# A change to a kernel

A Trainium2 kernel in raw Bass. Each change is traced through the code before it is run; then its result is given, and at the end why.

## The inputs

From the reference program:

~~~python
kernel_name = 'mk_xattn_ffn_d2_seqx_r8_d1ad93'
~~~

The reference program's inputs, by name, type and shape:

~~~text
x: float32 [4, 256, 256]
ctx_1024: float32 [4, 256, 128]
mask_BxS2_bf1: bool [4, 256]
L0_xattn_in_proj_w: float32 [256, 128]
L0_xattn_conv_w: float32 [256, 4]
L0_xattn_conv_b: float32 [256]
L0_xattn_x_proj_w: float32 [40, 256]
L0_xattn_dt_proj_w: float32 [256, 8]
L0_xattn_dt_proj_b: float32 [256]
L0_xattn_A_log: float32 [256, 16]
L0_xattn_D: float32 [256]
L0_ffn_gate_w: float32 [32, 256]
L0_ffn_w_gate_proj: float32 [32, 96, 256]
L0_ffn_w_up_proj: float32 [32, 96, 256]
L0_ffn_w_down_proj: float32 [32, 256, 96]
L1_xattn_Wq: float32 [256, 2048]
L1_xattn_Wk: float32 [128, 1024]
L1_xattn_Wv: float32 [128, 1024]
L1_xattn_Wo: float32 [2048, 256]
L1_ffn_centroids: float32 [16, 256]
L1_ffn_gate_bias: float32 [16]
L1_ffn_wg_s: float32 [256, 256]
L1_ffn_wu_s: float32 [256, 256]
L1_ffn_wd_s: float32 [256, 256]
L1_ffn_wg: float32 [16, 256, 128]
L1_ffn_wu: float32 [16, 256, 128]
L1_ffn_wd: float32 [16, 128, 256]
~~~

## The kernel

This version passes the check below. Parts that the changes do not touch are left out, as marked.

~~~python
from contextlib import ExitStack
import concourse.bass as bass
from concourse import mybir
F32 = mybir.dt.float32
F32R = mybir.dt.float32r
U8 = mybir.dt.uint8
ALU = mybir.AluOpType
ACT = mybir.ActivationFunctionType
AX_X = mybir.AxisListType.X
P = 128
BATCHES, SEQ, WIDTH = 4, 256, 256
TOKENS = BATCHES * SEQ
CHUNKS = TOKENS // P
HALVES = 2
HT = TOKENS // HALVES
HC = CHUNKS // HALVES
HB = BATCHES // HALVES
WH = WIDTH // P
# ... lines 19 to 22 left out
E1, I1, TOP1 = 16, 128, 2
# ... lines 24 to 28 left out
HEADS, KV_HEADS, HD = 16, 8, 128
GROUP = HEADS // KV_HEADS
# ... lines 31 to 47 left out
BLOCKS = HT * TOP1 // P + E1 - 1
PAIRS = (BLOCKS + 1) // 2
ROUNDS = HALVES * PAIRS
# ... lines 51 to 59 left out
        self.engine, self.sem, self.passed = engine, sem, {}
    def wait_ge(self, name, count):
        if count > self.passed.get(name, 0):
            self.engine.wait_ge(self.sem(name), count)
            self.passed[name] = count
# ... lines 65 to 76 left out
def build(nc, x, ctx_t, key_mask, in_proj_t, ssm_small, x_proj_t, dt_proj_t, gate_t, centroids_t, gate_bias,
          ffn0_w, attn_proj_w, attn_out_w, ffn1_w, out):
    stack = ExitStack()
    with stack:
        sem = Signals(nc, stack)
        top, region_of = [(nc.sbuf_base + 63) // 64 * 64], {}
        def place(name, shape, dtype=F32):
            size = 1
            for n in shape[1:]:
                size *= n
            size *= 1 if dtype == U8 else 4
            t = nc.alloc_sbuf_tensor_at(name, shape, dtype, offset=top[0])
            region_of[name] = top[0]
            top[0] += (size + 31) // 32 * 32
            return t
        def split_pair(name, shape):
            return (place(name + "_hi", shape, F32R), place(name + "_lo", shape, F32R))
        identity = place("identity", [P, P])
        x_tok = place("x_tok", [P, CHUNKS, WIDTH])
# ... lines 96 to 114 left out
        x_norm = place("x_norm", [P, HC, WIDTH])
# ... lines 116 to 119 left out
        logits = place("logits", [P, HC, E0])
# ... lines 121 to 124 left out
        route_t = place("route_t", [E0, HT])
# ... lines 126 to 131 left out
        top[0] = region_of["hidden0_hi"]
        fold_raw = [place(f"fold_raw{i}", [P, PIECE + WO_PIECE]) for i in range(2)]
        assert top[0] <= region_of["route_bc0"]
        top[0] = region_of["route_bc0"]
        fold_t = [place(f"fold_t{i}", [P, PIECE]) for i in range(2)]
        assert top[0] <= end
        top[0] = region_of["w2_hi"]
        fold_sb = [place(f"fold_sb{i}", [P, 2 * WO_PIECE]) for i in range(2)]
        assert top[0] <= region_of["gated0"]
        top[0] = region_of["gated0"]
# ... lines 142 to 144 left out
        top[0] = region_of["hidden2_lo"]
# ... lines 146 to 155 left out
        top[0] = end
# ... lines 157 to 169 left out
        for i, parts in enumerate((("u_sb", "delta"), ("delta_u", "z_gate"))):
            pair = []
# ... lines 172 to 176 left out
        top[0] = shared_region
        ctx_hi = place("ctx_hi", [P, TOKENS], F32R)
        ctx_lo = place("ctx_lo", [P, TOKENS], F32R)
        mask_bias = place("mask_bias", [P, BATCHES, SEQ])
# ... lines 181 to 188 left out
        attention_end = top[0]
        top[0] = region_of["gated0"]
        q_split = [split_pair(f"q_t{i}", [P, HT]) for i in range(4)]
        assert top[0] <= shared_region
        top[0] = (nc.sbuf_usable_end - 4 * E1 * PIECE) // 32 * 32
        assert top[0] >= attention_end
        experts = place("experts", [P, E1 * 3, WIDTH])
        experts_end = top[0]
        top[0] = region_of["xt_whole"]
# ... lines 198 to 203 left out
        weight_of = [place(f"weight_of{h}", [P, TOP1, HC]) for h in range(HALVES)]
        ends = place("ends", [P, TOP1 + 1, HC])
        slot_of_token = [place(f"slot_of_token{h}", [P, TOP1, HC], I32) for h in range(HALVES)]
        blocks_of = place("blocks_of", [P, E1])
        base_of = place("base_of", [P, E1])
        numbers = place("numbers", [P, BLOCKS])
        compared = place("compared", [P, 8, E1])
# ... lines 211 to 225 stand in the diff
        bank = [banks[:, i, :] for i in range(8)]
        decay_bank = [banks[:, 2 + EH * i:2 + EH * (i + 1), :] for i in range(2)]
        bc_dram = nc.dram_tensor("bc_scratch", (2 * DS, TOKENS), F32).ap()
        fold_dram = nc.dram_tensor("fold_scratch", (KV_HEADS, P, 2 * WO_PIECE), F32).ap()
        route_dram = [nc.dram_tensor(f"route_scratch{h}", (E0, HT), F32).ap() for h in range(HALVES)]
        slots_dram = [nc.dram_tensor(f"slots_scratch{h}", (BLOCKS * P, WIDTH), F32).ap() for h in range(HALVES)]
# ... lines 232 to 241 left out
        GROUPS, HEAD_UNITS = len(groups), len(heads)
        units0 = [(c, h) for h in range(HALVES) for c in range(FFN0_CHUNKS)]
        units1 = [(c, h) for h in range(HALVES) for c in range(SHARED_CHUNKS)]
        U0, U1 = len(units0), len(units1)
        units = [(0, c, h) for c, h in units0] + [(1, c, h) for c, h in units1]
        routed = [layer == 0 for layer, c, _ in units]
# ... lines 248 to 292 left out
        def half_and_pair(r):
            return divmod(r, PAIRS)
        def blocks_in(r):
            return min(2, BLOCKS - 2 * (r % PAIRS))
        def rows_of(dram, r):
# ... lines 298 to 304 stand in the diff
            return min(u for u, (n, _, h) in enumerate(units) if (n, h) == (layer, half))
        def ffn0_segments(c):
# ... lines 307 to 321 left out
        def half_of(k):
            return k % 2
# ... lines 324 to 351 left out
        def _(e):
            at = Waits(e, sem)
            held, misc_taken = {}, [0]
            def take(b, freed):
                if b in held:
                    at.wait_ge(*held[b])
                held[b] = freed
                return bank[b]
            def misc(key, freed, ring=(0, 1)):
                b = bank_of[key] = ring[misc_taken[0] % 2]
                misc_taken[0] += 1
                return take(b, freed)
# ... lines 364 to 421 left out
            def turn_x(k, w, ring=(0, 1)):
                at.wait_ge("x_norm", k - 1)
                ps = misc(("xt", k, w), ("xt_lo", 2 * (k - 2) + w + 1), ring)
                for j in range(HC):
                    last = e.transpose(ps[:, j * P:(j + 1) * P], x_norm[:, j, w * P:(w + 1) * P], identity[:, :])
                last.then_inc(sem("x_turn"), 1)
            def route_logits_whole():
                at.wait_ge("xt_whole", WH)
                at.wait_ge("ld_late", 64)
                ps = misc(("logits", 0), ("route_t", 1), (2, 3))
# ... lines 432 to 443 stand in the diff
                last.then_inc(sem("logits"), 1)
            def turn_logits(k, ring=(0, 1)):
                r = router_of(k)
                n = E0 if r < 2 else E1
                at.wait_ge("route_t", r + 1)
                freed = ("logits_kept", r + 1) if r < 2 else ("affinity", r - 1)
                ps = misc(("logits_t", r), freed, ring)
                for j in range(HC):
                    last = e.transpose(ps[:, j * n:(j + 1) * n], route_t[0:n, j * P:(j + 1) * P], identity[0:n, 0:n])
                last.then_inc(sem("logits_turn"), 1)
            def turn_route(k, ring=(0, 1)):
                r = router_of(k)
                n = E0 if r < 2 else E1
                at.wait_ge("route_w", r + 1)
                ps = misc(("route", r), ("route_rows", r + 1), ring)
                for j in range(HC):
                    last = e.transpose(ps[0:n, j * P:(j + 1) * P], route_w[:, j, 0:n], identity[:, :])
                last.then_inc(sem("route_turn"), 1)
            def gate_up_whole(u):
                w = w_whole[u % WHOLE_SLOTS]
                at.wait_ge(f"ld_whole{u % WHOLE_SLOTS}", 16 * (u // WHOLE_SLOTS + 1))
                at.wait_ge("xt_whole", WH)
# ... lines 466 to 472 left out
            def down_whole(u):
# ... lines 474 to 481 left out
                last.then_inc(sem("down"), 1)
            def gate_up(u):
# ... lines 484 to 498 left out
            def down(u):
# ... lines 500 to 513 left out
                last.then_inc(sem("down"), 1)
            def spread_route(u):
                at.wait_ge("route_rows", 1)
                at.wait_ge("consts", 7)
# ... lines 518 to 528 stand in the diff
                    e.matmul(ps[:, j * E1:HC * E1], every[:, :], flat[:, 0:(HC - j) * E1], start=False, stop=False)
                for j in range(HC):
                    last = e.matmul(ps[:, HC * E1:(HC + 1) * E1], every[:, :], sel[:, j, :], start=False,
                                    stop=j == HC - 1)
                last.then_inc(sem("places"), 1)
            def transition(k, step, ring=(0, 1)):
# ... lines 535 to 550 stand in the diff
                at.wait_ge(f"ld_fold{g % 2}", 32 * (g // 2 + 1))
                for k, (b, n) in enumerate(zip(fold_banks(2 * g), (4, 2))):
                    ps = take(b, ("fold_t", 2 * g + k + 1))
# ... lines 554 to 629 left out
            def project(g, q):
# ... lines 631 to 642 left out
            def scores(i):
# ... lines 644 to 654 left out
                last.then_inc(sem("scores"), 1)
            def turn_probs(i):
                at.wait_ge("normed", i + 1)
                ps = take(6, ("probs_t_lo", i + 1))
                for s in range(2):
                    for r in range(2):
                        last = e.transpose(ps[:, s * SEQ + r * P:s * SEQ + (r + 1) * P],
                                           probs[i % 3][:, r, s * P:(s + 1) * P], identity[:, :])
                last.then_inc(sem("probs_turn"), 1)
            def head_output(i):
                half, kv, q, b = heads[i]
                g, j = i // (GROUP * HB), i // HB
                at.wait_ge("ctx_tok_lo", HALVES)
                at.wait_ge("probs_t_lo", i + 1)
                p_hi, p_lo = probs_t[i % 2]
                ps = take(7, ("head_lo", j + 1)) if b == 0 else bank[7]
                for s in range(2):
                    t = (half * HB + b) * (SEQ // P) + s
                    last = product3(e, ps[:, b * SEQ:(b + 1) * SEQ], ctx_tok_hi[:, t, :], ctx_tok_lo[:, t, :],
                                    p_hi[:, s, :], p_lo[:, s, :], s == 0, s == 1)
                last.then_inc(sem("head"), 1)
            def project_out(i):
# ... lines 677 to 684 left out
                first, final = (kv, q) == (0, 0), (kv, q) == (KV_HEADS - 1, GROUP - 1)
                for w in range(WH):
                    ps = take(2 + w, (f"acc_copy{w}", 6 + half - 3)) if first else bank[2 + w]
# ... lines 688 to 693 stand in the diff
                if i < HEAD_UNITS:
                    scores(i)
                if 0 <= i - 2 < HEAD_UNITS:
                    turn_probs(i - 2)
                if 0 <= i - 3 < HEAD_UNITS:
                    head_output(i - 3)
                if 0 <= i - 4 < HEAD_UNITS:
                    project_out(i - 4)
                if i < HEAD_UNITS and i % HB == 0:
                    project(i // (GROUP * HB) + 1, i // HB % GROUP)
                if 3 <= i <= 8:
                    transition(5, i - 2, (2, 3))
# ... lines 706 to 788 stand in the diff
            transition(9, 2, (4, 5))
        @block.scalar
        def _(e):
            at = Waits(e, sem)
            def copy(out, source, name):
                e.activation(out, source, ACT.Copy).then_inc(sem(name), 1)
# ... lines 795 to 898 left out
                last.then_inc(sem("x_norm"), 1)
            def transition(k, step):
                if step == 0:
                    copy_acc(k)
                if step == 4 and k in SCALAR_NORMS:
                    normalise_x(k)
                if step in (5, 6):
                    round_x(k, step - 5)
                if step == 7:
                    move_logits(k)
                if step == 8:
                    if router_of(k) < 2:
                        raise_route(k)
                    else:
                        find_affinity(k)
            def activate_gate(u):
                at.wait_ge("gate", u + 1)
                if u >= 2:
                    at.wait_ge("mul", muls[u - 2])
                    at.wait_ge("hid", u - 1)
                e.activation(gated[u % 2][:, :], bank[4 + 2 * (u % 2)][:, :], ACT.Silu).then_inc(sem("silu"), 1)
            def round_hidden(u):
                if whole(u):
                    return
                at.wait_ge("hid", u + 1)
                at.wait_ge("down", u - 2)
                copy(hidden_split[u % 3][0][:, :], bank[5 + 2 * (u % 2)][:, :], "hid_hi")
# ... lines 926 to 1016 left out
            def round_projected(g, q):
                if g < GROUPS:
                    j = GROUP * g + q
                    at.wait_ge("q", j + 1)
                    at.wait_ge("scores", HB * (j - 3))
# ... lines 1022 to 1026 left out
            def round_head(i):
                if heads[i][3] == HB - 1:
# ... lines 1029 to 1031 left out
                    copy(head_out[j % 2][0][:, :], bank[7][:, :], "head_hi")
            def soften(i):
                at.wait_ge("masked", 2 * i + 2)
                at.wait_ge("probs_turn", i - 2)
                for r in range(2):
# ... lines 1037 to 1042 stand in the diff
            for i in range(HEAD_UNITS + 4):
                if 0 <= i - 2 < HEAD_UNITS:
                    round_probs(i - 2)
                if i < HEAD_UNITS:
# ... lines 1047 to 1049 left out
                if i < HEAD_UNITS and i % HB == 0:
                    round_projected(i // (GROUP * HB) + 1, i // HB % GROUP)
                if i in split_in_attention:
                    round_weights(split_in_attention[i])
                if 3 <= i <= 8:
# ... lines 1055 to 1095 stand in the diff
            at = Waits(e, sem)
            own = Chain(at, "vector_chain")
# ... lines 1098 to 1117 left out
            def find_variance(h):
                own.settle()
                for j in range(HC):
                    own.step(e.bn_aggr(mean_var[h][:, j, :], stats[h][:, j, :]))
                own.settle()
                e.tensor_scalar(rstd[h][:, :], mean_var[h][:, :, 1], LN_EPS, None, ALU.add).then_inc(sem("var"), 1)
            def normalise_x(k):
# ... lines 1125 to 1128 left out
                if k == 7:
                    at.wait_ge("scattered0", 16 * TOP1 * HC)
# ... lines 1131 to 1133 left out
                last.then_inc(sem("x_norm"), 1)
# ... lines 1135 to 1287 left out
                                       op0=ALU.mult, op1=ALU.add).then_inc(sem("base"), 1)
# ... lines 1289 to 1292 left out
            def find_slots(k):
# ... lines 1294 to 1299 left out
                e.tensor_scalar(slot_of_token[h][:, :, :], ends[:, 0:TOP1, :], -1.0, None,
                                ALU.add).then_inc(sem("slot_of"), 1)
            def find_expert_of(k):
# ... lines 1303 to 1312 left out
                e.tensor_scalar(expert_of[h][:, :], begun[:, :], -1.0, None, ALU.add).then_inc(sem("expert_of"), 1)
            def find_weights(k):
                h = half_of(k)
                own.settle()
                at.wait_ge("route_w", router_of(k) + 1)
                for m in range(TOP1):
                    own.step(e.tensor_tensor(chosen[:, :, :], place_of[:, :, :],
                                             ends[:, m, :].unsqueeze(2).broadcast_to([P, HC, E1]), ALU.is_equal))
                    own.settle()
                    own.step(e.tensor_tensor(chosen[:, :, :], chosen[:, :, :], route_w[:, :, 0:E1], ALU.mult))
                    own.settle()
                    own.step(e.tensor_reduce(weight_of[h][:, m, :], chosen[:, :, :], AX_X, ALU.add))
                    own.settle()
            def move_route(k):
# ... lines 1327 to 1329 left out
                e.tensor_copy(route_t[0:n, :], bank[bank_of["route", r]][0:n, :]).then_inc(sem("route_rows"), 1)
            def copy_acc(k):
                at.wait_ge(*finished(k))
                at.wait_ge("acc_turn", 2 * (k - 4))
                e.tensor_copy(acc_sb[:, 1, :], bank[acc_banks(k)[1]][:, :]).then_inc(sem("acc_copy1"), 1)
            def add_acc(k, pair):
                at.wait_ge("acc_turn", 2 * (k - 4) + pair + 1)
                add_to_x(half_of(k) * HC + 2 * pair, bank_of["acc", k, pair], "added", 2 * (k - 4) + pair + 1)
                if k < 8:
                    for l in range(2):
                        chunk_stats(half_of(k), 2 * pair + l)
            def transition(k, step):
# ... lines 1342 to 1358 left out
                if step == 12:
                    count_blocks(k)
# ... lines 1361 to 1367 stand in the diff
                g, h = gated[u % 2][:, :], bank[5 + 2 * (u % 2)][:, :]
                if whole(u):
                    e.tensor_tensor(h, g, h, ALU.mult).then_inc(sem("mul"), 1)
# ... lines 1371 to 1375 left out
                    at.wait_ge("down", u - 2)
                    e.tensor_tensor(hidden_whole[u % 3][:, :], h, route_bc[route_slot[u]][:, :],
                                    ALU.mult).then_inc(sem("hid"), 1)
                elif routed[u]:
                    e.tensor_tensor(h, g, h, ALU.mult).then_inc(sem("mul"), 1)
                    at.wait_ge("mul", muls[u])
                    at.wait_ge(f"ld_route{route_slot[u]}", route_landed[u])
                    e.tensor_tensor(h, h, route_bc[route_slot[u]][:, :], ALU.mult).then_inc(sem("hid"), 1)
                else:
                    e.scalar_tensor_tensor(out=h, in0=g, scalar=SHARED_RATIO, in1=h, op0=ALU.mult,
                                           op1=ALU.mult).then_inc(sem("hid"), 1)
            def rest_hidden(u):
                if whole(u):
                    return
                hi, lo = hidden_split[u % 3]
                at.wait_ge("hid_hi", nth_pair(u))
                split_rest(lo[:, :], bank[5 + 2 * (u % 2)][:, :], hi[:, :], "hid_lo")
# ... lines 1393 to 1401 left out
            e.tensor_scalar(decay[:, :, :], decay[:, :, :], -1.0, None, ALU.mult).then_inc(sem("decay_neg"), 1)
# ... lines 1403 to 1449 left out
                                    ALU.mult).then_inc(sem("mask_bias"), 1)
                    e.tensor_reduce(any_valid[:, :], mask_u8[:, :, :], AX_X, ALU.max).then_inc(sem("mask_bias"), 1)
# ... lines 1452 to 1482 left out
            def mask_scores(i):
                half, kv, q, b = heads[i]
                at.wait_ge("scores", i + 1)
                at.wait_ge("mask_bias", 1)
# ... lines 1487 to 1495 left out
            def rest_head(i):
                if heads[i][3] == HB - 1:
                    j = i // HB
# ... lines 1499 to 1504 stand in the diff
            for i in range(HEAD_UNITS + 4):
                if i < HEAD_UNITS:
                    mask_scores(i)
                if 0 <= i - 2 < HEAD_UNITS:
# ... lines 1509 to 1511 left out
                if 0 <= i - 3 < HEAD_UNITS:
                    rest_head(i - 3)
                if i < HEAD_UNITS and i % HB == 0:
                    rest_projected(i // (GROUP * HB) + 1, i // HB % GROUP)
                if 3 <= i <= 8:
# ... lines 1517 to 1592 stand in the diff
            own = Chain(at, "gpsimd_chain")
# ... lines 1594 to 1605 left out
            e.memset(identity[:, :], 0.0).then_inc(sem("consts"), 1)
# ... lines 1607 to 1626 left out
            def scan_drive(h, n):
# ... lines 1628 to 1633 left out
                e.tensor_tensor(drive[i % 2][:, :, :], delta_u[:, h, :, :],
                                b_rows[i % 3][:, :].unsqueeze(1).broadcast_to([P, EH, HT]),
                                ALU.mult).then_inc(sem("drive"), 1)
# ... lines 1637 to 1646 left out
            def make_sort_consts():
# ... lines 1648 to 1652 left out
                e.affine_select(out=earlier[:, :], in_=earlier[:, :], compare_op=ALU.is_ge, fill=0.0, base=-1,
# ... lines 1654 to 1668 stand in the diff
                at.wait_ge("routed", h * HC * TOP1)
                for m in range(TOP1):
                    for j in range(HC):
                        e.indirect_dma_start(
                            back[m * HC + j][:, :], None, outs_dram[h],
                            bass.IndirectOffsetOnAxis(slot_of_token[h][:, m, j:j + 1], 0)
                        ).then_inc(sem(f"back{m}"), 16)
            for u in range(U0):
# ... lines 1677 to 1683 left out
                if u == U0 - 8:
                    at.wait_ge("ctx_hi", 1)
# ... lines 1686 to 1689 left out
            def normalise(i):
                half, kv, q, b = heads[i]
                t = half * HB + b
                at.wait_ge("mask_bias", 2)
# ... lines 1694 to 1697 left out
                e.tensor_tensor(probs[i % 3][:, :, :], probs[i % 3][:, :, :],
                                row_scale[i % 3][:, :].unsqueeze(2).broadcast_to([P, 2, SEQ]),
                                ALU.mult).then_inc(sem("normed"), 1)
            for i in range(HEAD_UNITS + 4):
                if i < HEAD_UNITS:
# ... lines 1703 to 1705 left out
                if i == 5:
# ... lines 1707 to 1716 stand in the diff
        def _(e):
# ... lines 1718 to 1720 left out
            def fetch(p):
                if p >= PIECES:
                    return
                if p < WHOLE:
                    at.wait_ge("down", p - WHOLE_SLOTS + 1)
# ... lines 1726 to 1780 left out
            def store_out(k, pair):
                t = half_of(k) * HC + 2 * pair
                at.wait_ge("added", 2 * (k - 4) + pair + 1)
                at.wait_ge("routed", (k - 8) * TOP1 * HC + HC + 2 * pair + 2)
                e.dma_start(out_dram[:, t:t + 2, :], x_tok[:, t:t + 2, :]).then_inc(sem("out_stored"), 16)
# ... lines 1786 to 1845 left out
            def clear_slots(h):
                at.wait_ge("sort_consts", 1)
                e.dma_start(slots_dram[h].rearrange("(b p) w -> p b w", p=P),
                            nothing[:, :].unsqueeze(1).broadcast_to([P, BLOCKS, WIDTH])).then_inc(sem("cleared"), 16)
            def load_expert(x):
                at.wait_ge("y_added", 2 * HALVES)
                load(experts[:, 3 * x:3 * x + 3, :].rearrange("p k n -> p (k n)"), ffn1_w[SHARED_CHUNKS + x], "ld_experts")
# ... lines 1853 to 1859 stand in the diff
            def store_slots(r):
                if not 0 <= r < ROUNDS:
                    return
                at.wait_ge("slots_out", r + 1)
                e.dma_start(rows_of(outs_dram, r),
                            slots_out[r % 3][:, 0:blocks_in(r), :]).then_inc(sem(f"outs_stored{r % 3}"), 16)
# ... lines 1866 to 1873 left out
                    load_expert(EXPERT_LOADS[i])
# ... lines 1875 to 1886 stand in the diff
            at.wait_ge("route_stored", 16 * HALVES)
# ... lines 1888 to 1937 left out
~~~

## The check

Each version is built for the chip and then run in the instruction-level simulator with its race detector on. The run must end, and the outputs must be finite and agree with the reference within bounds. A version can fail by a data race, a semaphore race, a deadlock, NaN or inf, wrong values, a read of memory that it has not written, or a refusal by the build. The simulator fills memory that was never written with NaN and refuses most reads of bytes that still belong to an earlier tile.

## Change 1, to the kernel above

~~~diff
--- before.py
+++ after.py
@@ -211,15 +211,19 @@
         begun = place("begun", [P, BLOCKS])
         expert_of = [place(f"expert_of{h}", [P, BLOCKS], I32) for h in range(HALVES)]
         assert top[0] <= region_of["acc_sb"]
-        top[0] = region_of["mask_bias"]
+        top[0] = attention_end
         slots_in = [place(f"slots_in{i}", [P, 2, WIDTH]) for i in range(3)]
-        slots_t = [place(f"slots_t{i}", [P, WH, 2 * P]) for i in range(2)]
+        assert top[0] <= region_of["experts"]
+        top[0] = region_of["ctx_hi"]
         slots_gate = [place(f"slots_gate{i}", [P, 2, I1]) for i in range(2)]
         slots_hid = [place(f"slots_hid{i}", [P, 2, I1]) for i in range(2)]
         hid_t = [place(f"hid_t{i}", [P, 2 * P]) for i in range(2)]
+        assert top[0] <= region_of["mask_bias"]
+        top[0] = region_of["mask_bias"]
+        slots_t = [place(f"slots_t{i}", [P, WH, 2 * P]) for i in range(2)]
         slots_out = [place(f"slots_out{i}", [P, 2, WIDTH]) for i in range(3)]
         back = [place(f"back{i}", [P, WIDTH]) for i in range(TOP1 * HC)]
-        assert top[0] <= region_of["experts"]
+        assert top[0] <= attention_end
         top[0] = max(attention_end, experts_end)
         assert max(scan_end, top[0]) <= nc.sbuf_usable_end, (scan_end, top[0], nc.sbuf_usable_end)
         banks = stack.enter_context(nc.psum_tensor("bank", [P, 8, 512], F32))
@@ -298,7 +302,6 @@
             h, pair = half_and_pair(r)
             n = blocks_in(r)
             return dram[h][2 * pair * P:(2 * pair + n) * P, :].rearrange("(j p) w -> p j w", p=P)
-        GATHER_AFTER = {PAIRS + 3: 0, ROUNDS + 2: 1}
         def last_of(layer, half):
             return max(u for u, (n, _, h) in enumerate(units) if (n, h) == (layer, half))
         def first_of(layer, half):
@@ -432,12 +435,12 @@
                 for w in range(WH):
                     last = e.matmul(ps[0:E0, :], gate_raw[:, w, :], xt_whole[:, w, :], start=w == 0, stop=w == WH - 1)
                 last.then_inc(sem("logits"), 1)
-            def route_logits(k):
+            def route_logits(k, ring=(0, 1)):
                 r, half = router_of(k), half_of(k)
                 n, w_hi, w_lo = (E0, gate_hi, gate_lo) if r < 2 else (E1, cent_hi, cent_lo)
                 at.wait_ge("xt_lo", xt_turned(k))
                 at.wait_ge("gates_split", 4)
-                ps = misc(("logits", r), ("route_t", r + 1))
+                ps = misc(("logits", r), ("route_t", r + 1), ring)
                 for w in range(WH):
                     last = product3(e, ps[0:n, :], w_hi[:, w, :], w_lo[:, w, :], xt_hi[half][:, w, :],
                                     xt_lo[half][:, w, :], w == 0, w == WH - 1)
@@ -518,11 +521,11 @@
                 ps = take(2 + u, ("early_route", u + 1))
                 e.matmul(ps[:, :], route_pick[:, u * P:(u + 1) * P], route_t[:, :],
                          start=True, stop=True).then_inc(sem("spread"), 1)
-            def count_earlier(k):
+            def count_earlier(k, ring=(0, 1)):
                 r = router_of(k)
                 at.wait_ge("sel", r - 1)
                 at.wait_ge("sort_consts", 5)
-                ps = misc(("places", r), ("base", r - 1))
+                ps = misc(("places", r), ("base", r - 1), ring)
                 flat = sel[:, :, :].rearrange("p j n -> p (j n)")
                 e.matmul(ps[:, 0:HC * E1], earlier[:, :], flat, start=True, stop=False)
                 for j in range(1, HC):
@@ -535,16 +538,16 @@
                 if step in (1, 2):
                     turn_acc(k, step - 1, ring)
                 if step in (5, 6):
-                    turn_x(k, step - 5)
+                    turn_x(k, step - 5, ring)
                 if step == 7:
-                    route_logits(k)
+                    route_logits(k, ring)
                 if step == 8:
-                    turn_logits(k)
+                    turn_logits(k, ring)
                 if step == 11:
                     if router_of(k) < 2:
-                        turn_route(k)
+                        turn_route(k, ring)
                     else:
-                        count_earlier(k)
+                        count_earlier(k, ring)
             def fold_turn(g):
                 raw = fold_raw[g % 2]
                 at.wait_ge("consts", 3)
@@ -688,6 +691,55 @@
                     cut = slice(q * WIDTH + w * P, q * WIDTH + (w + 1) * P)
                     last = product3(e, ps[:, :], hi[:, cut], lo[:, cut], h_hi[:, :], h_lo[:, :], first, final)
                 last.then_inc(sem("out"), 1)
+            expert = {}
+            def find_experts(r):
+                if r >= ROUNDS:
+                    return
+                h, pair = half_and_pair(r)
+                at.wait_ge("expert_of", h + 1)
+                for j in range(blocks_in(r)):
+                    expert[r, j] = e.value_load(expert_of[h][0:1, 2 * pair + j:2 * pair + j + 1],
+                                                min_val=0, max_val=E1 - 1)
+            def turn_slots(r):
+                if r >= ROUNDS:
+                    return
+                n = blocks_in(r)
+                at.wait_ge(f"ld_slots{r % 3}", 16 * (r // 3 + 1))
+                ps = take(0, ("slots_t", r + 1))
+                for j in range(n):
+                    for w in range(WH):
+                        last = e.transpose(ps[:, (w * 2 + j) * P:(w * 2 + j + 1) * P],
+                                           slots_in[r % 3][:, j, w * P:(w + 1) * P], identity[:, :])
+                last.then_inc(sem("slots_turn"), 1)
+            def gate_up_slots(r):
+                at.wait_ge("ld_experts", 16 * E1)
+                at.wait_ge("slots_t", r + 1)
+                ps = take(4 + r % 2, ("slots_hid", r + 1))
+                for j in range(blocks_in(r)):
+                    for w in range(WH):
+                        last = e.matmul(ps[:, j * WIDTH:(j + 1) * WIDTH].rearrange("p (k i) -> p k i", k=2),
+                                        slots_t[r % 2][:, w, j * P:(j + 1) * P],
+                                        experts[:, bass.ds(expert[r, j] * 3, 2), w * P:(w + 1) * P],
+                                        start=w == 0, stop=w == WH - 1)
+                last.then_inc(sem("slots_gate_up"), 1)
+            def turn_hid(r):
+                if not 0 <= r < ROUNDS:
+                    return
+                at.wait_ge("slots_hid", r + 1)
+                ps = take(7, ("hid_t", r + 1))
+                for j in range(blocks_in(r)):
+                    last = e.transpose(ps[:, j * P:(j + 1) * P], slots_hid[r % 2][:, j, :], identity[:, :])
+                last.then_inc(sem("hid_turn"), 1)
+            def down_slots(r):
+                if not 0 <= r < ROUNDS:
+                    return
+                at.wait_ge("hid_t", r + 1)
+                ps = take(2 + r % 2, ("slots_out", r + 1))
+                for j in range(blocks_in(r)):
+                    last = e.matmul(ps[:, j * WIDTH:(j + 1) * WIDTH], hid_t[r % 2][:, j * P:(j + 1) * P],
+                                    experts[:, bass.ds(expert[r, j] * 3 + 2, 1), :].rearrange("p a n -> p (a n)"),
+                                    start=True, stop=True)
+                last.then_inc(sem("slots_down"), 1)
             for q in range(GROUP):
                 project(0, q)
             for i in range(HEAD_UNITS + 4):
@@ -706,83 +758,38 @@
                 if HEAD_UNITS // 2 + 3 <= i < HEAD_UNITS // 2 + 15:
                     transition(6, i - HEAD_UNITS // 2 - 3)
                 if i == HEAD_UNITS:
-                    gate_up(U0)
-            expert = {}
-            def find_experts(r):
-                if r >= ROUNDS:
-                    return
-                h, pair = half_and_pair(r)
-                at.wait_ge("expert_of", h + 1)
-                for j in range(blocks_in(r)):
-                    expert[r, j] = e.value_load(expert_of[h][0:1, 2 * pair + j:2 * pair + j + 1],
-                                                min_val=0, max_val=E1 - 1)
-            def turn_slots(r):
-                if r >= ROUNDS:
-                    return
-                n = blocks_in(r)
-                at.wait_ge(f"ld_slots{r % 3}", 16 * (r // 3 + 1))
-                ps = take(6, ("slots_t", r + 1))
-                for j in range(n):
-                    for w in range(WH):
-                        last = e.transpose(ps[:, (w * 2 + j) * P:(w * 2 + j + 1) * P],
-                                           slots_in[r % 3][:, j, w * P:(w + 1) * P], identity[:, :])
-                last.then_inc(sem("slots_turn"), 1)
-            def gate_up_slots(r):
-                at.wait_ge("ld_experts", 16 * E1)
-                at.wait_ge("slots_t", r + 1)
-                ps = take(4 + r % 2, ("slots_hid", r + 1))
-                for j in range(blocks_in(r)):
-                    for w in range(WH):
-                        last = e.matmul(ps[:, j * WIDTH:(j + 1) * WIDTH].rearrange("p (k i) -> p k i", k=2),
-                                        slots_t[r % 2][:, w, j * P:(j + 1) * P],
-                                        experts[:, bass.ds(expert[r, j] * 3, 2), w * P:(w + 1) * P],
-                                        start=w == 0, stop=w == WH - 1)
-                last.then_inc(sem("slots_gate_up"), 1)
-            def turn_hid(r):
-                if not 0 <= r < ROUNDS:
-                    return
-                at.wait_ge("slots_hid", r + 1)
-                ps = take(7, ("hid_t", r + 1))
-                for j in range(blocks_in(r)):
-                    last = e.transpose(ps[:, j * P:(j + 1) * P], slots_hid[r % 2][:, j, :], identity[:, :])
-                last.then_inc(sem("hid_turn"), 1)
-            def down_slots(r):
-                if not 0 <= r < ROUNDS:
-                    return
-                at.wait_ge("hid_t", r + 1)
-                ps = take(2 + r % 2, ("slots_out", r + 1))
-                for j in range(blocks_in(r)):
-                    last = e.matmul(ps[:, j * WIDTH:(j + 1) * WIDTH], hid_t[r % 2][:, j * P:(j + 1) * P],
-                                    experts[:, bass.ds(expert[r, j] * 3 + 2, 1), :].rearrange("p a n -> p (a n)"),
-                                    start=True, stop=True)
-                last.then_inc(sem("slots_down"), 1)
-            gate_up(U0 + 1)
-            transition(7, 1)
-            down(U0)
-            transition(7, 2)
-            find_experts(0)
-            turn_slots(0)
-            down(U0 + 1)
-            for r in range(ROUNDS + 2):
+                    find_experts(0)
+                    turn_slots(0)
+                if i == HEAD_UNITS + 1:
+                    find_experts(1)
+                    gate_up_slots(0)
+                    turn_slots(1)
+            routing = (1, 6)
+            for r in range(1, ROUNDS + 2):
                 find_experts(r + 1)
                 turn_slots(r + 1)
                 if r < ROUNDS:
                     gate_up_slots(r)
                 turn_hid(r - 1)
-                if r == ROUNDS:
-                    gate_up(U0 + 2)
-                if r == ROUNDS + 1:
-                    gate_up(U0 + 3)
+                if r >= ROUNDS:
+                    gate_up(U0 + r - ROUNDS)
                 down_slots(r - 2)
                 if r == 1:
-                    transition(7, 5)
-                    transition(7, 6)
-                if r in (2, 3):
-                    transition(7, r + 5)
-                if r == 5:
-                    transition(7, 11)
-                if r in (6, 7):
-                    transition(8, r - 5)
+                    transition(7, 1, routing)
+                    transition(7, 2, routing)
+                if r == 2:
+                    transition(7, 5, routing)
+                    transition(7, 6, routing)
+                if r in (3, 4):
+                    transition(7, r + 4, routing)
+                if r == 6:
+                    transition(7, 11, routing)
+            down(U0)
+            gate_up(U0 + 2)
+            down(U0 + 1)
+            gate_up(U0 + 3)
+            transition(8, 1, (2, 3))
+            transition(8, 2, (2, 3))
             down(U0 + 2)
             down(U0 + 3)
             transition(9, 1, (4, 5))
@@ -1037,6 +1044,22 @@
                     last = e.activation(probs[i % 3][:, r, :], scores_sb[i % 2][:, r, :], ACT.Exp, scale=-1.0,
                                         bias=row_min[i % 2][:, r:r + 1], accum_out=row_sum[i % 3][:, r:r + 1])
                 last.then_inc(sem("exp"), 1)
+            def copy_slots(r):
+                if r >= ROUNDS:
+                    return
+                at.wait_ge("slots_turn", r + 1)
+                at.wait_ge("slots_gate_up", r - 1)
+                n = blocks_in(r) * P
+                copy(slots_t[r % 2][:, :, 0:n], bank[0][:, :].rearrange("p (w s) -> p w s", w=WH)[:, :, 0:n], "slots_t")
+            def activate_slots(r):
+                if r >= ROUNDS:
+                    return
+                at.wait_ge("slots_gate_up", r + 1)
+                at.wait_ge("slots_hid", r - 1)
+                n = blocks_in(r)
+                e.activation(slots_gate[r % 2][:, 0:n, :],
+                             bank[4 + r % 2][:, :].rearrange("p (j k i) -> p j k i", j=2, k=2)[:, 0:n, 0, :],
+                             ACT.Silu).then_inc(sem("slots_silu"), 1)
             copy_acc(5)
             for q in range(GROUP):
                 round_projected(0, q)
@@ -1055,41 +1078,28 @@
                     transition(5, i - 2)
                 if HEAD_UNITS // 2 + 3 <= i < HEAD_UNITS // 2 + 15:
                     transition(6, i - HEAD_UNITS // 2 - 3)
-            def copy_slots(r):
-                if r >= ROUNDS:
-                    return
-                at.wait_ge("slots_turn", r + 1)
-                at.wait_ge("slots_gate_up", r - 1)
-                n = blocks_in(r) * P
-                copy(slots_t[r % 2][:, :, 0:n], bank[6][:, :].rearrange("p (w s) -> p w s", w=WH)[:, :, 0:n], "slots_t")
-            def activate_slots(r):
-                if r >= ROUNDS:
-                    return
-                at.wait_ge("slots_gate_up", r + 1)
-                at.wait_ge("slots_hid", r - 1)
-                n = blocks_in(r)
-                e.activation(slots_gate[r % 2][:, 0:n, :],
-                             bank[4 + r % 2][:, :].rearrange("p (j k i) -> p j k i", j=2, k=2)[:, 0:n, 0, :],
-                             ACT.Silu).then_inc(sem("slots_silu"), 1)
+                if i == HEAD_UNITS:
+                    copy_slots(0)
+                if i == HEAD_UNITS + 1:
+                    activate_slots(0)
+                    copy_slots(1)
             copy_acc(7)
-            activate_gate(U0)
-            round_hidden(U0)
-            activate_gate(U0 + 1)
-            round_hidden(U0 + 1)
-            copy_slots(0)
-            for r in range(ROUNDS + 2):
+            for r in range(1, ROUNDS + 2):
                 copy_slots(r + 1)
                 activate_slots(r)
-                if r == 0:
-                    transition(8, 0)
-                if r == 1:
+                if r == 2:
                     transition(7, 5)
                     transition(7, 6)
-                if r in (2, 3):
-                    transition(7, r + 5)
+                if r in (3, 4):
+                    transition(7, r + 4)
                 if r >= ROUNDS:
-                    activate_gate(U0 + 2 + r - ROUNDS)
-                    round_hidden(U0 + 2 + r - ROUNDS)
+                    activate_gate(U0 + r - ROUNDS)
+                    round_hidden(U0 + r - ROUNDS)
+            activate_gate(U0 + 2)
+            transition(8, 0)
+            round_hidden(U0 + 2)
+            activate_gate(U0 + 3)
+            round_hidden(U0 + 3)
             transition(9, 0)
         @block.vector
         def _(e):
@@ -1361,7 +1371,6 @@
                     find_slots(k)
                 if step == 13:
                     find_expert_of(k)
-                    find_weights(k)
             def multiply_hidden(u):
                 at.wait_ge("silu", u + 1)
                 at.wait_ge("up", u + 1)
@@ -1499,6 +1508,40 @@
                     hi, lo = head_out[j % 2]
                     at.wait_ge("head_hi", j + 1)
                     split_rest(lo[:, :], bank[7][:, :], hi[:, :], "head_lo")
+            def multiply_slots(r):
+                if r >= ROUNDS:
+                    return
+                n = blocks_in(r)
+                at.wait_ge("slots_silu", r + 1)
+                at.wait_ge("hid_turn", r - 1)
+                e.tensor_tensor(slots_hid[r % 2][:, 0:n, :], slots_gate[r % 2][:, 0:n, :],
+                                bank[4 + r % 2][:, :].rearrange("p (j k i) -> p j k i", j=2, k=2)[:, 0:n, 1, :],
+                                ALU.mult).then_inc(sem("slots_hid"), 1)
+            def copy_hid(r):
+                if not 0 <= r < ROUNDS:
+                    return
+                n = blocks_in(r) * P
+                at.wait_ge("hid_turn", r + 1)
+                at.wait_ge("slots_down", r - 1)
+                e.tensor_copy(hid_t[r % 2][:, 0:n], bank[7][:, 0:n]).then_inc(sem("hid_t"), 1)
+            def keep_slots(r):
+                if not 0 <= r < ROUNDS:
+                    return
+                n = blocks_in(r)
+                at.wait_ge("slots_down", r + 1)
+                at.wait_ge(f"outs_stored{r % 3}", 16 * (r // 3))
+                e.tensor_copy(slots_out[r % 3][:, 0:n, :].rearrange("p j w -> p (j w)"),
+                              bank[2 + r % 2][:, 0:n * WIDTH]).then_inc(sem("slots_out"), 1)
+            def add_routed(h):
+                for m in range(TOP1):
+                    at.wait_ge(f"back{m}", 16 * HC * (h + 1))
+                    for j in range(HC):
+                        i = m * HC + j
+                        if m > 0:
+                            at.wait_ge("routed", h * HC * TOP1 + j + 1)
+                        e.scalar_tensor_tensor(out=x_tok[:, h * HC + j, :], in0=back[i][:, :],
+                                               scalar=weight_of[h][:, m, j:j + 1], in1=x_tok[:, h * HC + j, :],
+                                               op0=ALU.mult, op1=ALU.add).then_inc(sem("routed"), 1)
             copy_acc(5)
             for q in range(GROUP):
                 rest_projected(0, q)
@@ -1517,76 +1560,49 @@
                     transition(5, i - 2)
                 if HEAD_UNITS // 2 + 3 <= i < HEAD_UNITS // 2 + 17:
                     transition(6, i - HEAD_UNITS // 2 - 3)
-            def multiply_slots(r):
-                if r >= ROUNDS:
-                    return
-                n = blocks_in(r)
-                at.wait_ge("slots_silu", r + 1)
-                at.wait_ge("hid_turn", r - 1)
-                e.tensor_tensor(slots_hid[r % 2][:, 0:n, :], slots_gate[r % 2][:, 0:n, :],
-                                bank[4 + r % 2][:, :].rearrange("p (j k i) -> p j k i", j=2, k=2)[:, 0:n, 1, :],
-                                ALU.mult).then_inc(sem("slots_hid"), 1)
-            def copy_hid(r):
-                if not 0 <= r < ROUNDS:
-                    return
-                n = blocks_in(r) * P
-                at.wait_ge("hid_turn", r + 1)
-                at.wait_ge("slots_down", r - 1)
-                e.tensor_copy(hid_t[r % 2][:, 0:n], bank[7][:, 0:n]).then_inc(sem("hid_t"), 1)
-            def keep_slots(r):
-                if not 0 <= r < ROUNDS:
-                    return
-                n = blocks_in(r)
-                at.wait_ge("slots_down", r + 1)
-                at.wait_ge(f"outs_stored{r % 3}", 16 * (r // 3))
-                e.tensor_copy(slots_out[r % 3][:, 0:n, :].rearrange("p j w -> p (j w)"),
-                              bank[2 + r % 2][:, 0:n * WIDTH]).then_inc(sem("slots_out"), 1)
-            def add_routed(h):
-                for m in range(TOP1):
-                    at.wait_ge(f"back{m}", 16 * HC * (h + 1))
-                    for j in range(HC):
-                        i = m * HC + j
-                        if m > 0:
-                            at.wait_ge("routed", h * HC * TOP1 + j + 1)
-                        e.scalar_tensor_tensor(out=x_tok[:, h * HC + j, :], in0=back[i][:, :],
-                                               scalar=weight_of[h][:, m, j:j + 1], in1=x_tok[:, h * HC + j, :],
-                                               op0=ALU.mult, op1=ALU.add).then_inc(sem("routed"), 1)
+                if i == HEAD_UNITS // 2 + 18:
+                    find_weights(6)
+                if i == HEAD_UNITS + 2:
+                    multiply_slots(0)
             copy_acc(7)
-            multiply_hidden(U0)
-            add_acc(7, 0)
-            rest_hidden(U0)
-            multiply_hidden(U0 + 1)
-            add_acc(7, 1)
-            rest_hidden(U0 + 1)
-            find_variance(half_of(7))
-            for r in range(ROUNDS + 2):
+            for r in range(1, ROUNDS + 2):
                 multiply_slots(r)
                 copy_hid(r - 1)
-                if r == 0:
-                    transition(8, 0)
+                if r == 1:
+                    transition(7, 1)
+                    transition(7, 2)
+                    transition(7, 3)
+                if r == 2:
                     transition(7, 4)
                 keep_slots(r - 2)
-                if r == 1:
+                if r == 2:
                     transition(7, 5)
                     transition(7, 6)
-                if r == 4:
+                if r == 5:
                     transition(7, 9)
                     transition(7, 10)
-                if r == 5:
+                if r == 6:
                     transition(7, 12)
-                if r in (6, 7):
-                    transition(8, r - 5)
                 if r == 8:
                     transition(7, 13)
+                if r == 10:
+                    find_weights(7)
                 if r == PAIRS + 7:
                     add_routed(0)
                 if r >= ROUNDS:
-                    multiply_hidden(U0 + 2 + r - ROUNDS)
-                    rest_hidden(U0 + 2 + r - ROUNDS)
+                    multiply_hidden(U0 + r - ROUNDS)
+                    rest_hidden(U0 + r - ROUNDS)
+            multiply_hidden(U0 + 2)
+            transition(8, 0)
+            rest_hidden(U0 + 2)
+            multiply_hidden(U0 + 3)
+            rest_hidden(U0 + 3)
+            transition(8, 1)
+            transition(8, 2)
             transition(9, 0)
+            add_routed(1)
             transition(9, 1)
             transition(9, 2)
-            add_routed(1)
         @block.gpsimd
         def _(e):
             at = Waits(e, sem)
@@ -1654,15 +1670,13 @@
                                 pattern=[[1, P]], channel_multiplier=-1).then_inc(sem("sort_consts"), 1)
                 e.iota(numbers[:, :], pattern=[[1, BLOCKS]], base=1, channel_multiplier=0,
                        allow_small_or_imprecise_dtypes=True).then_inc(sem("sort_consts"), 1)
-            def scatter_x(h):
+            def scatter_x(h, i):
+                m, j = divmod(i, HC)
                 at.wait_ge("x_norm", 5 + h)
                 at.wait_ge("slot_of", h + 1)
                 at.wait_ge("cleared", 16 * HALVES)
-                for m in range(TOP1):
-                    for j in range(HC):
-                        e.indirect_dma_start(
-                            slots_dram[h], bass.IndirectOffsetOnAxis(slot_of_token[h][:, m, j:j + 1], 0),
-                            x_norm[:, j, :], None).then_inc(sem(f"scattered{h}"), 16)
+                e.indirect_dma_start(slots_dram[h], bass.IndirectOffsetOnAxis(slot_of_token[h][:, m, j:j + 1], 0),
+                                     x_norm[:, j, :], None).then_inc(sem(f"scattered{h}"), 16)
             def gather_outs(h):
                 for i in range(3):
                     at.wait_ge(f"outs_stored{i}", 16 * (((h + 1) * PAIRS - i + 2) // 3))
@@ -1707,10 +1721,11 @@
                     scale_norm(1, 6)
                 if i == HEAD_UNITS // 2 + 6:
                     scale_norm(0, 7)
-                if i == HEAD_UNITS // 2 + 17:
-                    scatter_x(0)
+                if 0 <= i - HEAD_UNITS // 2 - 17 < TOP1 * HC:
+                    scatter_x(0, i - HEAD_UNITS // 2 - 17)
             scale_norm(1, 8)
-            scatter_x(1)
+            for i in range(TOP1 * HC):
+                scatter_x(1, i)
             gather_outs(0)
             gather_outs(1)
         @block.sync
@@ -1853,7 +1868,6 @@
             def load_slots(r):
                 if r >= ROUNDS:
                     return
-                at.wait_ge("out", HEADS * HALVES)
                 at.wait_ge(f"scattered{r // PAIRS}", 16 * TOP1 * HC)
                 at.wait_ge("slots_turn", r - 2)
                 load(slots_in[r % 3][:, 0:blocks_in(r), :], rows_of(slots_dram, r), f"ld_slots{r % 3}")
@@ -1875,12 +1889,11 @@
             for r in range(3):
                 load_slots(r)
             for r in range(ROUNDS + 2):
+                load_slots(r + 3)
                 store_slots(r - 2)
-                load_slots(r + 3)
-                if r in (PAIRS + 9, PAIRS + 10):
-                    store_out(8, r - PAIRS - 9)
-            for pair in range(HC // 2):
-                store_out(9, pair)
+            for k in (8, 9):
+                for pair in range(HC // 2):
+                    store_out(k, pair)
             at.wait_ge("bc_stored", 16 * HALVES)
             for i in range(2):
                 at.wait_ge(f"fold_stored{i}", 16 * KV_HEADS // 2)
~~~

### Trace

1. Hunks in order.
 - Placement: `slots_in` goes to `attention_end`. `slots_gate`, `slots_hid` and `hid_t` go to `ctx_hi`. `slots_t`, `slots_out` and `back` go to `mask_bias`.
 - `GATHER_AFTER` is dropped. PE helpers `route_logits`, `count_earlier` and `transition` take a `ring`.
 - PE: slot helpers move above the head loop, and rounds 0 and 1 start at i = 64 and 65. Bank 6 becomes bank 0 for `slots_t`. Routing uses ring (1, 6), the shared units follow the rounds, and transition 8 uses (2, 3).
 - Scalar and vector: matching reorder. `find_weights` becomes separate calls, and `add_routed(1)` now precedes `transition(9, 1)`.
 - GpSimd: `scatter_x(h, i)` issues one DMA per call.
 - Sync: the `out` wait goes, `load_slots(r + 3)` precedes `store_slots(r - 2)`, and output stores come last.

2. Sizes. BLOCKS = 8 + 15 = 23, PAIRS = 12, ROUNDS = 24, HEAD_UNITS = 64. `slots_gate`, `slots_hid` and `hid_t` take 2048 bytes per family, 6144 in all, inside the 8192 bytes of `ctx_hi` and `ctx_lo`. `slots_t` takes 2 * 2048 = 4096, exactly `mask_bias`. `slots_out` takes 6144 and `back` 8192, so that chain is 18432 bytes. `slots_in` takes 6144 between `attention_end` and `experts`. The addresses of both ends are left out, so these totals cannot be finished.

3. Is `mask_bias` still read when `copy_slots(0)` writes `slots_t0`? Scalar has passed `soften(63)`, which waits `masked` at 128, after the vector used the mask for unit 63. `copy_slots(0)` and `copy_slots(1)` write only those 4096 bytes. Closed by that wait.

4. Can `slots_gate` overwrite `ctx_hi` too early? `activate_slots(0)` waits `slots_gate_up` 1. That matmul follows all 64 `scores` and every `project` on PE, and the Trainium skill's TensorE page states that matmuls complete in program order. `hid_t` comes later, after `hid_turn`. `slots_out` is first written after `slots_down` 1, behind `project_out(63)` on PE. Nothing is left open among the printed users.

5. `slots_in` lost `at.wait_ge("out", HEADS * HALVES)`. It no longer lies in the attention region, so that wait is not needed there; `scattered0` at 128 still guards its source rows. `scatter_x(0, i)` runs at trips 49 to 56, m and j from `divmod(i, 4)`, eight increments of 16. The count matches.

6. Banks. `turn_slots` uses `take(0, ...)` and `copy_slots` reads `bank[0]`. `routing = (1, 6)` avoids 0, 2 to 5 and 7, which the rounds use. `take` waits on the previous holder of each, such as `probs_t_lo` for bank 6. The pairs agree on both sides.

7. Does the sync queue lock? At its r = 9, `load_slots(12)` waits for `scattered1`, and store 7 sits behind it. `keep_slots(10)` needs that store, but the scatter needs `slot_of` 2, produced around vector r = 6. At that trip `keep_slots(4)` needs only store 1, issued at sync r = 3. PE `find_experts(12)` at r = 11 needs `expert_of` 2 from vector r = 8. The chain moves.

8. Tail progress. PE r = 24 issues `gate_up(U0)` then `down_slots(22)`; vector does `copy_hid(23)`, `keep_slots(22)`, then the hidden product. At r = 25 bank 7 waits `hid_t` 24, already due. PE `down(U0 + 1)` precedes `gate_up(U0 + 3)`, while vector does `multiply_hidden(U0 + 2)` then copies accumulator 8. No cycle appears. `acc_banks` is left out.

9. `find_weights(6)` runs at i = 50, after step 13 at i = 48, and `find_weights(7)` at r = 10, after step 13 at r = 8. `ends` and `place_of` for half 0 are read before transition 7 rewrites them. Both calls settle the chain after each step.

10. Half 0 of `x_tok`: `add_routed(0)` is at r = 19, and `add_acc(8, 0)` now follows instead of preceding. Between them the vector emits `slots_hid` and `hid_t` increments, PE waits on those, and vector waits on the resulting `slots_down`. That round trip comes after the routed additions, so they are ordered.

11. Half 1 of `x_tok` has new neighbours: `transition(9, 0)`, `add_routed(1)`, `transition(9, 1)`. For m = 0 the four additions raise `routed` from 8 to 12. For m = 1 each waits `routed` at 9, 10, 11, 12, which covers only the m = 0 writes. The m = 1 writes to `x_tok[:, 4..7, :]` then raise it to 13 through 16.

12. What covers those last writes before `add_acc(9, 0)` reads and writes chunks 4 and 5? Its printed wait is `at.wait_ge("acc_turn", 2 * (k - 4) + pair + 1)`, value 11. PE raises that after the accumulator copies of `transition(9, 0)`, issued before `add_routed(1)`. The producer chain of `acc_turn` 11 and 12 therefore contains no m = 1 addition. Nothing printed waits for `routed` 13 or above on the vector engine.

13. Could queue order suffice? The skill's VectorE page says the DRAIN does not make a same-engine read-after-write safe, and a semaphore is wanted. One intervening op removed the stale read in its measurement, but the kernel itself waits in `add_routed` across three intervening ops, which points to a detector that asks for the edge. The distance from m = 1, j = 0 to the add on chunk 4 is of that same kind.

14. Could `add_to_x` hold the edge inside? Its lines are left out and unchanged. Its arguments name `added` and a count, which would order the addition against later statistics and, in the old order, against `add_routed(1)`. Formerly no `routed` addition to half 1 preceded it, so a wait on `routed` there had no purpose. `own.settle` counts the vector chain, which these additions do not increment.

15. `store_out(9, pair)` waits both `added` and `routed` at 14 or 16, so the output DMA is ordered with both adders. It does not order the adders with each other.

16. Ranking: placement, bank ownership and progress hold as far as printed. The missing edge between the m = 1 half of `add_routed(1)` and `add_acc(9, ...)` is present on every schedule and sits near the end. The forecast is a data race on `x_tok`, with the unseen body of `add_to_x` as the residual doubt.

Verdict before the run: it fails with a data race (chance of passing: 24 in 100).

### Result

The version deadlocked.

~~~text
DeadlockException: Deadlock detected!
simulate(): machine quiescent with 44 timeline(s) still parked — deadlock:
  core 0 I-1872: parked on SemWait { wait: SyncWait { sync_type: semaphore, id: 156, ant_name: Some("acc_copy0"), wait_mode: sem_ge_imm, wait_value: Some(3), wait_reg: None }, receive_overhead_ns: 29 }
  core 0 I-6097: parked on SemWait { wait: SyncWait { sync_type: semaphore, id: 125, ant_name: Some("x_turn"), wait_mode: sem_ge_imm, wait_value: Some(7), wait_reg: None }, receive_overhead_ns: 8 }
[cut]
~~~

## Trying a fix

The cut message parks I-1872 on `acc_copy0` 3 and I-6097 on `x_turn` 7; it names no engine. Count 3 is what `project_out` records when it takes bank 2 for half 0 (`6 + half - 3`), so a second taker waits for the copy of accumulator 6. By the formula in `turn_x`, `x_turn` 7 belongs to k = 5, w = 0. PE calls `transition(5, i - 2, (2, 3))`; at i = 7 the changed line `turn_x(k, step - 5, ring)` sends that turn to bank 2, likely taken by `project_out(1)` at i = 5. The copy needs the later units: a cycle. Transitions before 7 need banks 0 and 1 after step 2, as before; setting this in `transition` also covers unprinted calls. Separately, trace steps 11 to 13 name a missing `routed` edge, also mended.

~~~diff
--- before.py
+++ after.py
@@ -538,4 +538,6 @@
                 if step in (1, 2):
                     turn_acc(k, step - 1, ring)
+                if k < 7 and step > 2:
+                    ring = (0, 1)
                 if step in (5, 6):
                     turn_x(k, step - 5, ring)
@@ -1602,4 +1604,5 @@
             transition(9, 0)
             add_routed(1)
+            at.wait_ge("routed", HALVES * HC * TOP1)
             transition(9, 1)
             transition(9, 2)
~~~

Transition 5 turns x with ring (0, 1) again, while transition 7 keeps (1, 6), so PE never asks for an open accumulator bank. The added wait for `routed` 16 follows all sixteen additions on the vector queue, so it can always pass and orders `add_acc(9, 0)` behind them. What remains is what the deadlock hid: unprinted placements, and unprinted weight fetches on the sync queue that may wait for `down` before the rounds. A pass is somewhat more likely than not. Chance of passing: 66 in 100.

The patched version passed the check.

The pass bears out the bank cycle's cure; the patched version was not run on a chip. The `routed` wait was not tested alone, and 14 would cover pair 0, so 16 orders it behind chunks 6 and 7 too. `transition` keeps the forwarded ring for k of 7 or more; the printed call of transition 5 could be mended instead. That `project_out(1)` holds bank 2 at i = 5 rests on left-out lines, and so does what `finished` makes the copy of accumulator 6 wait for. The order of the calls is printed: `transition(6, 0)` comes at i = 35, while PE is stopped at i = 7.

## Why change 1 failed

The rule comes from the code: a bank's next taker waits for the release its holder recorded. Before the change, the defaults of `turn_x` kept the x turns off the accumulator banks. The wait is in PE's own program, so by the code a chip would hang too. For `x_tok`, the settled rule is the skill's: queue order alone does not make a same-engine read-after-write safe. No run showed that second fault, and the left-out body of `add_to_x` could hold the edge.

The trace in hindsight. Step 6 went wrong: it tested `routing = (1, 6)` and `bank[0]`, then closed with "The pairs agree on both sides." It assumed that only new calls get a new ring. Step 1 had listed `transition` beside `route_logits` and `count_earlier` as taking a `ring`, but did not separate them: `transition` had the parameter already, and what is new is that it forwards it beyond `turn_acc`. No step visited the unchanged caller `transition(5, i - 2, (2, 3))`. Step 8 sought cycles only in the tail, so step 16's statement that bank ownership and progress hold was false.

Steps 11 to 13 named a second fault, a missing edge between the last `routed` additions and `add_acc(9, ...)`. The deadlock came first, so the failing run neither showed nor refuted that race. The patched version waits for `routed` at 16 there. Step 10 closed the half 0 case through a round trip of later increments without citing a completion rule. The patched version adds no wait there and passed, so the check asked for none.

To carry over. When a helper starts forwarding an argument to calls that did not get it before, run every existing caller that passes a non-default value. For a bank ring, compare each step's bank with its current holder and the semaphore value that frees it.
